# A change to a kernel

A Trainium2 kernel in raw Bass. Each change is traced through the code before it is run; then its result is given, and at the end why.

## The inputs

From the reference program:

~~~python
kernel_name = 'mk_flamingo_gated_d2_seqx_r4_70f2af'
~~~

The reference program's inputs, by name, type and shape:

~~~text
x: float32 [4, 512, 256]
ctx_1024: float32 [4, 64, 256]
mask_1x1xSxS2_ik0: int32 [1, 1, 512, 64]
g_xattn: float32 [2]
g_ffn: float32 [2]
L0_xattn_Wq: float32 [256, 256]
L0_xattn_Wk: float32 [256, 256]
L0_xattn_Wv: float32 [256, 256]
L0_xattn_Wo: float32 [256, 256]
L0_ffn_Wr: float32 [256, 8]
L0_ffn_br: float32 [8]
L0_ffn_W1: float32 [8, 256, 1024]
L0_ffn_b1: float32 [8, 1024]
L0_ffn_W2: float32 [8, 1024, 512]
L0_ffn_b2: float32 [8, 512]
L0_ffn_W3: float32 [8, 512, 256]
L0_ffn_b3: float32 [8, 256]
L1_xattn_Wq_w: float32 [256, 256]
L1_xattn_Wq_b: float32 [256]
L1_xattn_Wk_w: float32 [256, 256]
L1_xattn_Wk_b: float32 [256]
L1_xattn_Wv_w: float32 [256, 256]
L1_xattn_Wv_b: float32 [256]
L1_xattn_Wo_w: float32 [256, 256]
L1_xattn_Wo_b: float32 [256]
L1_ffn_gate_w: float32 [2, 256]
L1_ffn_w1: float32 [2, 256, 1024]
L1_ffn_b1: float32 [2, 1024]
L1_ffn_w2: float32 [2, 1024, 256]
L1_ffn_b2: float32 [2, 256]
L1_ffn_sw1: float32 [256, 1024]
L1_ffn_sb1: float32 [1024]
L1_ffn_sw2: float32 [1024, 256]
L1_ffn_sb2: float32 [256]
~~~

## The kernel

This version passes the check below. Parts that the changes do not touch are left out, as marked.

~~~python
import numpy as np
from contextlib import ExitStack
import concourse.bass as bass
from concourse import mybir
F32 = mybir.dt.float32
F32R = mybir.dt.float32r
BF16 = mybir.dt.bfloat16
I32 = mybir.dt.int32
ALU = mybir.AluOpType
ACT = mybir.ActivationFunctionType
AX = mybir.AxisListType
B, S, D = 4, 512, 256
# ... lines 13 to 15 left out
P = 128
T = B * S
# ... lines 18 to 22 left out
E0, F1, F2 = 8, 1024, 512
E1, FH = 2, 1024
M1, M2, MH = F1 // P, F2 // P, FH // P
SLOT = 256
HALVES = SLOT // P
SLOTS0 = T // SLOT + E0 - 1
# ... lines 29 to 34 left out
BITS = 4
HIDDEN_BANKS = (2, 3, 6, 7)
DRAIN_UNITS = 3
def f32(ap):
    return ap.bitcast(F32)
# ... lines 40 to 88 left out
def sigmoid_attention(nc, k, io):
    QUADS = PAIRS // C
    NORMS = [(0, 0), (1, 0), (2, 0), (3, 0), (0, 1), (1, 1), (2, 1), (3, 1)]
    NTH = {n: i for i, n in enumerate(NORMS)}
# ... lines 93 to 95 left out
    ctx = ExitStack()
    with ctx:
        def sb(name, shape, dt=F32):
            return ctx.enter_context(nc.sbuf_tensor(f"a_{name}", shape, dt))
        def sem(name):
            k["spent"].append(nc.alloc_semaphore(name=f"a_{name}"))
            return k["spent"][-1]
# ... lines 103 to 132 left out
        bn_ok, mv_ok, rs_ok, ln_step = sem("bn_ok"), sem("mv_ok"), sem("rs_ok"), sem("ln_step")
        n1_ok, t1_done, th1_ok, tl1_ok = (sem(n) for n in ("n1_ok", "t1_done", "th1_ok", "tl1_ok"))
# ... lines 135 to 137 left out
        y_done, y_used, lg_done, lg_ok = (sem(n) for n in ("y_done", "y_used", "lg_done", "lg_ok"))
# ... lines 139 to 173 left out
        def _(pool):
# ... lines 175 to 216 left out
            for q in range(1, LAST):
                b, kind = NORMS[q]
# ... lines 219 to 235 left out
        def _(act):
# ... lines 237 to 239 left out
            def q_hi(b):
                act.wait_ge(q_done, b + 1)
                if b >= 2:
                    act.wait_ge(s_done, PAIRS * (b - 1))
                nc.scalar.activation(qT_hi[:, b % 2], ps[:, 2:4, :], ACT.Copy).then_inc(qh_ok, 1)
# ... lines 245 to 285 left out
            def spread(j):
                for a in range(2):
                    r = slice(2 * HD * j, 2 * HD * (j + 1))
                    nc.scalar.activation(kz_hi[r, :, :, j, a, :].rearrange("p c b n -> p (c b) n"),
                                         kT[r].rearrange("p c b n -> p (c b) n"), ACT.Copy, scale=odd[r, a:a + 1]).then_inc(kzh_ok, 1)
# ... lines 291 to 320 left out
        def _(dve):
            def statistics(b, kind):
                q = NTH[b, kind]
                if kind == 0:
                    for i in range(TB):
                        last = nc.vector.bn_stats(ln_st[:, i, :], k["x"][:, b * TB + i, :])
                    last.then_inc(bn_ok, 1)
                dve.wait_ge(bn_ok, 3 * q + 1)
                for i in range(TB):
                    last = nc.vector.bn_aggr(ln_mv[:, q, i, :], ln_st[:, i, :])
                last.then_inc(bn_ok, 1)
                dve.wait_ge(bn_ok, 3 * q + 2)
                nc.vector.tensor_scalar(ln_var[:], ln_mv[:, q, :, 1], EPS, None, ALU.add).then_inc(bn_ok, 1)
                dve.wait_ge(bn_ok, 3 * q + 3)
                nc.vector.tensor_scalar(ln_rstd[:, q].bitcast(I32), ln_var[:].bitcast(I32), -0.5, float(RSQRT_SEED),
                                        ALU.mult, ALU.add).then_inc(mv_ok, 1)
                dve.wait_ge(mv_ok, q + 1)
                if kind or not b:
                    normalise_on_vector(nc, dve, ln_mv[:, q], ln_var[:], last_tmp[:], ln_rstd[:, q], ln_shift[:, q], last_step,
                                        b + kind).then_inc(rs_ok, 1)
            def norm_1(b):
                dve.wait_ge(x_ld[b], 16)
                statistics(b, 0)
# ... lines 344 to 448 left out
        def _(pe):
            def input_T(b):
                if b:
                    pe.wait_ge(n1_ok, b)
                    pe.wait_ge(tl1_ok, b)
                else:
                    pe.wait_ge(n0_ok, 2)
                if b >= 3:
                    pe.wait_ge(th2_ok, b - 2)
                for c in range(C):
                    for i in range(TB):
                        last = nc.tensor.transpose(ps[:, c, i * P:(i + 1) * P], xq[:, i, c * P:(c + 1) * P], k["ident"][:])
                last.then_inc(t1_done, 1)
# ... lines 462 to 493 left out
                        last = nc.tensor.transpose(ps[:, c, i * P:(i + 1) * P], k["xn"][:, b * TB + i, c * P:(c + 1) * P], k["ident"][:])
# ... lines 495 to 551 left out
            for s in range(B + 1):
# ... lines 553 to 563 left out
                if 2 <= s < B:
                    pe.wait_ge(tl1_ok, min(s + 2, B))
# ... lines 566 to 582 left out
def softmax_attention(nc, k, io):
    NORMS = [(0, 0), (1, 0), (2, 0), (3, 0), (0, 1), (1, 1), (2, 1), (3, 1)]
    NTH = {n: i for i, n in enumerate(NORMS)}
# ... lines 586 to 592 left out
    ctx = ExitStack()
    with ctx:
        def sb(name, shape, dt=F32):
            return ctx.enter_context(nc.sbuf_tensor(f"s_{name}", shape, dt))
        def sem(name):
            return ctx.enter_context(nc.semaphore(f"s_{name}"))
# ... lines 599 to 621 left out
        bn_ok, mv_ok, rs_ok, ln_step = sem("bn_ok"), sem("mv_ok"), sem("rs_ok"), sem("ln_step")
        n1_ok, t1_done, th1_ok, tl1_ok = (sem(n) for n in ("n1_ok", "t1_done", "th1_ok", "tl1_ok"))
# ... lines 624 to 628 left out
        y_done, y_used, lg_done, lg_ok = (sem(n) for n in ("y_done", "y_used", "lg_done", "lg_ok"))
        fb_ld, f1_ld, f2_ld = sem("fb_ld"), [sem(f"f1_ld{h}") for h in range(2)], [sem(f"f2_ld{h}") for h in range(2)]
        f1h_ok, f1l_ok, f2h_ok, f2l_ok = (sem(n) for n in ("f1h_ok", "f1l_ok", "f2h_ok", "f2l_ok"))
        u_hb, u_relu, u_hh, u_hl, u_y, u_used = (sem(n) for n in ("u_hb", "u_relu", "u_hh", "u_hl", "u_y", "u_used"))
        WQ, WO = range(2)
        ps = k["ps"]
        kb_ld, ctxh_ok, ctxl_ok, kwh_ok, kwl_ok, kp_done, kT_ok, kzh_ok, kzl_ok, vp_done, vz_ok = (
# ... lines 636 to 641 stand in the diff
        plain = pT[:].rearrange("p j n -> p (j n)")
        kT, kT_hi = (plain[:, a * B * C * KEYS:(a + 1) * B * C * KEYS] for a in range(2))
# ... lines 644 to 652 left out
        block = ctx.enter_context(nc.Block(no_gpsimd_drain=True))
        @block.sync
        def _(sp):
            sp.dma_start(bk[:], io["bk"]).then_inc(kb_ld, 16)
            sp.dma_start(bv[:], io["bv"]).then_inc(kb_ld, 16)
            sp.wait_ge(bo0, 1)
            sp.dma_start(bo[0:1, :], io["bo"]).then_inc(c_ld, 16)
            sp.dma_start(mask_i[:], io["mask"]).then_inc(c_ld, 16)
            sp.dma_start(rw[:], io["rw"][1]).then_inc(c_ld, 16)
            sp.dma_start(bq[:], io["bq"]).then_inc(fb_ld, 16)
            sp.dma_start(k["fb1"][:], io["fb1"]).then_inc(fb_ld, 16)
# ... lines 664 to 670 left out
        def _(pool):
            def gather(b):
                for t in range(b * TB, (b + 1) * TB):
                    pool.indirect_dma_start(out=k["xn"][:, t, :], out_offset=None, in_=k["ys0"],
                                            in_offset=bass.IndirectOffsetOnAxis(ap=k["back0"][:, t:t + 1], axis=0)).then_inc(yg_ok[b], 16)
            def spread(b):
                for c in range(C):
                    last = nc.gpsimd.tensor_tensor(kz_lo[:, b, c].rearrange("p (h n) -> p h n", n=KEYS),
                                                   by_head(f32(kT_lo))[:, b * C + c:b * C + c + 1, :].to_broadcast([P, HPC, KEYS]),
# ... lines 680 to 692 stand in the diff
                if n < NT:
                    pool.wait_ge(mx_ok, n + 1)
                    nc.gpsimd.tensor_tensor(sc[:, n % 3], sc[:, n % 3], top[:, n % 2, :, None].to_broadcast([P, HEADS, KEYS]),
                                            ALU.subtract).then_inc(sub_ok, 1)
# ... lines 697 to 700 left out
                if 1 <= n < B:
                    spread(n)
                if n in W1_AT:
                    h = W1_AT.index(n)
                    pool.wait_ge(f1h_ok, h + 1)
                    nc.gpsimd.tensor_tensor(sw1_lo(h), f32(sw1_lo(h)), f32(sw1_hi(h)), ALU.subtract).then_inc(f1l_ok, 1)
            for h in range(2):
                pool.wait_ge(f2h_ok, h + 1)
                nc.gpsimd.tensor_tensor(sw2_lo(h), f32(sw2_lo(h)), f32(sw2_hi(h)), ALU.subtract).then_inc(f2l_ok, 1)
        @block.scalar
        def _(act):
            def norm(b, kind, out, done):
                q = NTH[b, kind]
                act.wait_ge(rs_ok, q + 1)
# ... lines 715 to 718 left out
            def norm_1(b):
                if b:
                    act.wait_ge(t1_done, b)
                norm(b, 0, xq, n1_ok)
            def transposed_hi(b, done, ok):
                act.wait_ge(done, b + 1)
                nc.scalar.activation(k["xT_hi"][:, :, b * S:(b + 1) * S], ps[:, 0:2, :], ACT.Copy).then_inc(ok, 1)
            def q_hi(b):
                act.wait_ge(q_done, b + 1)
                if b >= 2:
                    act.wait_ge(s_done, TB * (b - 1))
                for m in range(C):
                    last = nc.scalar.activation(qT_hi[:, b % 2, m], ps[:, 2 + m, :], ACT.Identity, bias=bq[:, m:m + 1])
                last.then_inc(qh_ok, 1)
# ... lines 733 to 755 left out
            for h in range(HPC):
                nc.scalar.activation(of_head(kz_hi, h), by_head(kT_hi), ACT.Copy, scale=k["head_rows"][:, h:h + 1]).then_inc(kzh_ok, 1)
# ... lines 758 to 769 stand in the diff
                    q_hi(b + 1)
                if r == 3 and 0 <= b - 1 < B:
# ... lines 772 to 787 left out
                if r == 1 and b + 2 < B:
                    norm_1(b + 2)
                if r == 2 and 0 <= b - 2 < B:
                    norm(b - 2, 1, k["xn"][:, (b - 2) * TB:(b - 1) * TB, :], n2_ok)
                if r == 3 and b + 2 < B:
                    transposed_hi(b + 2, t1_done, th1_ok)
# ... lines 794 to 797 left out
                        nc.scalar.activation(sw2_hi(h), f32(sw2_lo(h)), ACT.Copy).then_inc(f2h_ok, 1)
                if n in FIRST:
# ... lines 800 to 806 stand in the diff
                last.then_inc(bn_ok, 1)
                dve.wait_ge(bn_ok, 3 * q + 1)
# ... lines 809 to 814 stand in the diff
                nc.vector.tensor_scalar(ln_rstd[:, q].bitcast(I32), ln_var[:].bitcast(I32), -0.5, float(RSQRT_SEED),
                                        ALU.mult, ALU.add).then_inc(mv_ok, 1)
# ... lines 817 to 823 stand in the diff
                                               in1=xb, op0=ALU.mult, op1=ALU.add).then_inc(xa_ok, 1)
                if b == 0:
# ... lines 826 to 832 stand in the diff
                                        f32(k["xT_hi"][:, :, b * S:(b + 1) * S]), ALU.subtract).then_inc(tl, 1)
            def q_lo(b):
                dve.wait_ge(qh_ok, b + 1)
                for m in range(C):
                    last = nc.vector.scalar_tensor_tensor(out=qT_lo[:, b % 2, m], in0=ps[:, 2 + m, :], scalar=bq[:, m:m + 1],
                                                          in1=f32(qT_hi[:, b % 2, m]), op0=ALU.add, op1=ALU.subtract)
# ... lines 839 to 857 left out
            def residual(b):
                dve.wait_ge(y_done, b + 1)
                xb = k["x"][:, b * TB:(b + 1) * TB, :]
                nc.vector.scalar_tensor_tensor(out=xb, in0=ps[:, 0:2, :].rearrange("p a (t d) -> p (a t) d", d=D), scalar=k["tg"][:, 1:2],
                                               in1=xb, op0=ALU.mult, op1=ALU.add).then_inc(y_used, 1)
                dve.wait_ge(y_used, b + 1)
# ... lines 864 to 867 left out
            def hidden(u):
                if u:
                    dve.wait_ge(u_y, HALVES * u)
                for m in range(MH):
# ... lines 872 to 875 left out
                    nc.vector.tensor_tensor(uh_lo[:, m], u32[:, m % TB, :], f32(uh_hi[:, m]), ALU.subtract).then_inc(u_hl, 1)
            def add_shared(u):
                for t in range(HALVES):
                    dve.wait_ge(u_y, HALVES * u + t + 1)
                    x_tile = k["x"][:, u * HALVES + t, :]
# ... lines 881 to 883 left out
            nc.vector.tensor_tensor(ctx_lo.rearrange("p c b t n -> p (c b) t n"),
                                    k["ctx_raw"][:].rearrange("p c b n -> p (c b) n")[:, :, None, :].to_broadcast([P, C * B, 2, KEYS]),
                                    f32(ctx_hi.rearrange("p c b t n -> p (c b) t n")), ALU.subtract).then_inc(ctxl_ok, 1)
            for w in range(2):
                dve.wait_ge(kwh_ok, w + 1)
                nc.vector.tensor_tensor(kw_lo[:, w], w_raw[:, w], f32(kw_hi[:, w]), ALU.subtract).then_inc(kwl_ok, 1)
            for w in range(2):
                dve.wait_ge(wh_ok, w + 1)
                nc.vector.tensor_tensor(w_lo[:, w], w_raw[:, 2 + w], f32(w_hi[:, w]), ALU.subtract).then_inc(wl_ok, 1)
# ... lines 893 to 897 left out
            nc.vector.tensor_tensor(rw_lo[:], rw[:], f32(rw_hi[:]), ALU.subtract).then_inc(cst_ok, 1)
            nc.vector.tensor_tensor(bo_lo[:], bo[:], f32(bo_hi[:]), ALU.subtract).then_inc(cst_ok, 1)
            nc.vector.tensor_copy(ones_r[:].rearrange("p (a n) -> p a n", a=2), cap[:, 0:1, :].to_broadcast([P, 2, KEYS])).then_inc(cst_ok, 1)
            dve.wait_ge(cst_ok, 6)
# ... lines 902 to 910 stand in the diff
                src = value_rows(b).rearrange("p (j a d) -> p j a d", a=2, d=HD)
                for a in range(2):
                    r = slice(a * KEYS, (a + 1) * KEYS)
# ... lines 914 to 920 stand in the diff
            dve.wait_ge(cap_ok, 2)
            for n in range(TICKS):
                b, r = divmod(n, TB)
                if n < NT:
# ... lines 925 to 938 stand in the diff
                    if b + 2 < B:
                        transposed_lo(b + 2, th1_ok, tl1_ok)
                    if 0 <= b - 1 < B:
                        dve.wait_ge(oh_ok, b)
                        nc.vector.tensor_tensor(oT_lo[:], ps[:, 2:4, :], f32(oT_hi[:]), ALU.subtract).then_inc(ol_ok, 1)
# ... lines 944 to 950 left out
        def _(pe):
            def input_T(b):
                pe.wait_ge(n1_ok, b + 1)
                if b:
                    pe.wait_ge(tl1_ok, b)
                for c in range(C):
                    for i in range(TB):
                        last = nc.tensor.transpose(ps[:, c, i * P:(i + 1) * P], xq[:, i, c * P:(c + 1) * P], k["ident"][:])
                last.then_inc(t1_done, 1)
            def q_proj(b):
                pe.wait_ge(tl1_ok, b + 1)
# ... lines 962 to 1017 left out
                        last = nc.tensor.transpose(ps[:, c, i * P:(i + 1) * P], k["xn"][:, b * TB + i, c * P:(c + 1) * P], k["ident"][:])
# ... lines 1019 to 1042 left out
            def second_layer(u):
                pe.wait_ge(f2l_ok, 2)
                for t in range(HALVES):
                    if u:
                        pe.wait_ge(u_used, HALVES * (u - 1) + t + 1)
# ... lines 1048 to 1059 left out
            for m in range(C):
                for c in range(C):
                    w = slice(m * P, (m + 1) * P)
# ... lines 1063 to 1075 stand in the diff
            pe.wait_ge(cst_ok, 6)
            pe.wait_ge(kzh_ok, HPC)
            scores(0)
            for n in range(TICKS):
# ... lines 1080 to 1091 left out
                if r == 0:
                    if b + 1 < B:
                        q_proj(b + 1)
                    if 0 <= b - 2 < B:
                        pe.wait_ge(tl1_ok, min(b + 2, B))
# ... lines 1097 to 1099 left out
                if r == 1 and 0 <= b - 3 < B:
                    if b == 3:
                        pe.wait_ge(y_used, b - 1)
                    logits(b - 3)
                if r == 2 and b + 2 < B:
                    if b >= 2:
                        pe.wait_ge(y_used, b - 1)
# ... lines 1107 to 1109 left out
                if r == 3 and 0 <= b - 2 < B:
                    pe.wait_ge(tl1_ok, min(b + 3, B))
                    pe.wait_ge(y_used, b - 1)
# ... lines 1113 to 1123 left out
def routing_steps(nc, k, L, sb, sem):
    E = E1 if L else E0
# ... lines 1126 to 1139 left out
    over = sb("over", [P, E, T // SLOT])
    slots = sb("slots", [P, E])
# ... lines 1142 to 1148 left out
        sem(n) for n in ("r_chain", "consts", "oh_ok", "pre_ok", "pos_ok", "scat", "meta_ok"))
# ... lines 1150 to 1152 left out
    def on_pool(pool, meanwhile):
# ... lines 1154 to 1166 left out
        for t in range(NT):
            pool.indirect_dma_start(out=xs, out_offset=bass.IndirectOffsetOnAxis(ap=pos[:, t:t + 1], axis=0),
                                    in_=k["xn"][:, t, :], in_offset=None).then_inc(scat, 16)
# ... lines 1170 to 1174 left out
    def on_dve(dve, between=lambda step: None):
# ... lines 1176 to 1187 left out
        if L:
            link(nc.vector.tensor_reduce(top[:], lg[:], AX.X, ALU.max))
            nc.vector.tensor_tensor(eq[:], lg[:], top[:, :, None].to_broadcast([P, NT, E]), ALU.subtract).then_inc(exp_step, 1)
# ... lines 1191 to 1226 left out
def slots_of(nc, eng, meta, e, most):
    word = eng.value_load(meta[0:1, bass.ds(e, 1)], min_val=0, max_val=(((E0 << BITS) + most) << BITS) + most)
    why = "the table is built with these bounds"
    n0 = nc.s_assert_within(eng.snap(word & ((1 << BITS) - 1)), 0, most - 1, skip_runtime_bounds_check_because=why)
    n1 = nc.s_assert_within(eng.snap((word >> BITS) & ((1 << BITS) - 1)), 0, most, skip_runtime_bounds_check_because=why)
    v = nc.s_assert_within(eng.snap(word >> 2 * BITS), 0, E0, skip_runtime_bounds_check_because=why)
    return n0, n1, v
def experts_phase(nc, k, io):
    BL = M1 + M2
    ctx = ExitStack()
    with ctx:
        def sb(name, shape, dt=F32):
            return ctx.enter_context(nc.sbuf_tensor(f"e_{name}", shape, dt))
        def sem(name):
            return ctx.enter_context(nc.semaphore(f"e_{name}"))
        w1_raw, w2_raw, w3_raw = sb("w1_raw", [P, M1, C, P]), sb("w2_raw", [P, M2, M1, P]), sb("w3_raw", [P, M2, D])
        w1_hi, w2_hi, w3_hi = sb("w1_hi", [P, M1, C, P], F32R), sb("w2_hi", [P, M2, M1, P], F32R), sb("w3_hi", [P, M2, D], F32R)
        w1_lo, w2_lo, w3_lo = sb("w1_lo", [P, M1, C, P], F32R), sb("w2_lo", [P, M2, M1, P], F32R), sb("w3_lo", [P, M2, D], F32R)
# ... lines 1245 to 1265 stand in the diff
        ps, meta, xs, ys = k["ps"], k["meta0"], k["xs0"], k["ys0"]
        vz = k["vz"]
# ... lines 1268 to 1271 left out
        step, over = sb("r_step", [P, UNITS]), sb("r_over", [P, E0, UNITS])
        slots, some, ends, seen, ones, word = (sb(n, [P, w]) for n, w in (
            ("r_slots", E0), ("r_some", E0), ("r_ends", E0 + 1), ("r_prior", E0 + 1), ("r_ones", E0), ("r_word", E0)))
        spare, count = sb("r_spare", [P, E0]), sb("r_count", [P, SLOTS0 + 1])
        past, rowf = sb("r_past", [P, SLOTS0 + 1, E0]), sb("r_rowf", [P, SLOTS0 + 1])
        rows = sb("r_rows", [1, SLOTS0 + 1], I32)
        skip, visit, visit_ok = sb("r_skip", [P, SLOTS0 + 1, E0]), sb("r_visit", [1, SLOTS0 + 1], I32), sem("visit_ok")
        bounds, posy = sb("r_bounds", [P, E0]), sb("r_posy", [P, NT])
        after, gone = sb("r_after", [P, NT, E0]), sb("r_gone", [P, NT])
        consts, r_link, r_oh_ok, r_ranked, r_pos_ok, meta_ok, rows_ok = (
            sem(n) for n in ("consts", "r_link", "r_oh_ok", "r_ranked", "r_pos_ok", "meta_ok", "rows_ok"))
        CONSTS = UNITS + SLOTS0 + 1 + E0 + 4
# ... lines 1284 to 1296 stand in the diff
                        cols = slice(h * M2 // 2, (h + 1) * M2 // 2)
                        sp.dma_start(w2_raw[:, cols], io["W2"][bass.ds(e * P, P), cols]).then_inc(w2_ld[h], 16)
                    sp.wait_ge(w3l_ok, v + 1)
                    sp.dma_start(w3_raw[:], io["W3"][bass.ds(e * P, P)]).then_inc(w3_ld, 16)
                sp.end_ifs()
# ... lines 1302 to 1307 stand in the diff
            sp.wait_ge(fw_st, 16 * 2 * (E1 + 1))
        @block.gpsimd
        def _(pool):
            def bucket_of(s):
                block = pool.value_load(rows[0:1, bass.ds(s, 1)], min_val=0, max_val=E0 * UNITS)
                return xs[bass.ds(block * SLOT, SLOT), :].rearrange("(t p) d -> p t d", p=P)
            def result_of(s):
                return ys[bass.ds((s + 1) * SLOT, SLOT), :].rearrange("(t p) d -> p t d", p=P)
            def slot(s, e=None):
                pool.wait_ge(gt_done, s + 1)
                pool.dma_start(xg[:], bucket_of(s + 1)).then_inc(xg_ld, 16)
                pool.wait_ge(y_used, HALVES * s + HALVES)
                if e is not None:
                    pool.dma_start(b3e[:], io["b3"][:, bass.ds(e * D, D)]).then_inc(b3_ld, 16)
                pool.dma_start(result_of(s - 1), yo[:]).then_inc(y_st, 16)
            for j in range(UNITS):
                nc.gpsimd.memset(step[:, j:j + 1], float(j * SLOT)).then_inc(consts, 1)
            nc.gpsimd.memset(ones[:], 1.0).then_inc(consts, 1)
            nc.gpsimd.memset(ends[:, 0:1], 0.0).then_inc(consts, 1)
            nc.gpsimd.memset(seen[:, 0:1], 0.0).then_inc(consts, 1)
            nc.gpsimd.memset(meta[:], 0).then_inc(consts, 1)
            for e in range(E0):
                nc.gpsimd.memset(bounds[:, e:e + 1], float((e + 1) * T)).then_inc(consts, 1)
            for j in range(SLOTS0 + 1):
                nc.gpsimd.memset(count[:, j:j + 1], float(j)).then_inc(consts, 1)
            pool.wait_ge(r_pos_ok, 1)
            for t in range(LAST * TB, NT):
                pool.indirect_dma_start(out=xs, out_offset=bass.IndirectOffsetOnAxis(ap=k["pos0"][:, t:t + 1], axis=0),
                                        in_=k["xn"][:, t, :], in_offset=None).then_inc(k["scat0"], 16)
            nc.clear_and_free_semaphores(k["spent"])
            nc.gpsimd.memset(warm[:], 0.0).then_inc(zero_ok, 1)
            nc.gpsimd.memset(yo[:], 0.0).then_inc(zero_ok, 1)
            pool.dma_start(b3e[:], io["b3"][:, 0:D]).then_inc(b3_ld, 16)
            pool.wait_ge(zero_ok, 2)
            pool.dma_start(ys[0:SLOT, :].rearrange("(t p) d -> p t d", p=P), yo[:]).then_inc(y_st, 16)
            pool.wait_ge(rows_ok, 1)
            pool.wait_ge(k["scat0"], 16 * NT)
            pool.dma_start(xg[:], bucket_of(0)).then_inc(xg_ld, 16)
            pool.wait_ge(meta_ok, 3)
            with pool.Fori(0, E0) as e:
                n0, n1, v = slots_of(nc, pool, meta, e, SLOTS0)
                with pool.If(n0 < n1):
                    slot(n0, e)
                    with pool.If(n0 + 1 < n1):
                        with pool.Fori(n0 + 1, n1) as s:
                            slot(s)
                    pool.end_ifs()
# ... lines 1355 to 1361 stand in the diff
                for m in range(BL):
                    act.wait_ge(hb_done, s * BL + m + 2)
                    act.wait_ge(hl_ok, s * BL + m + 1)
                    nc.scalar.activation(h32[:, m % RING], ps[:, HIDDEN_BANKS[m % RING], 0:SLOT], ACT.Gelu,
                                         bias=be[:, m:m + 1]).then_inc(gelu_ok, 1)
                    if v is not None and m in W2_AT:
                        i = W2_AT.index(m)
                        if i % 2 == 0:
                            act.wait_ge(w2_ld[i // 2], 16 * v + 16)
                        nc.scalar.activation(w2_hi[:, i], w2_raw[:, i], ACT.Copy).then_inc(w2h_ok, 1)
                    if v is not None and m == W3_AT:
                        act.wait_ge(w3_ld, 16 * v + 16)
                        act.wait_ge(y_done, (s + 1) * HALVES + 1)
                        nc.scalar.activation(w3_hi[:], w3_raw[:], ACT.Copy).then_inc(w3h_ok, 1)
                    if m == M1 - 1:
# ... lines 1377 to 1380 left out
            act.sem_inc(gelu_ok, RING)
# ... lines 1382 to 1384 left out
            def first_weights(v):
                act.wait_ge(w1_ld, 16 * v + 16)
# ... lines 1387 to 1389 left out
            act.wait_ge(zero_ok, 1)
            first_weights(0)
            transposed(0)
            act.wait_ge(meta_ok, 3)
            with act.Fori(0, E0) as e:
# ... lines 1395 to 1401 stand in the diff
                            slot(s)
                    act.end_ifs()
# ... lines 1404 to 1406 left out
        def _(dve):
            def transposed(s):
                dve.wait_ge(gh_ok, s + 1)
                nc.vector.tensor_tensor(gT_lo[:], ps[:, 0, :].rearrange("p (c n) -> p c n", c=C), f32(gT_hi[:]),
                                        ALU.subtract).then_inc(gl_ok, 1)
            def finish(s, loads):
                dve.wait_ge(b3_ld, 16 * loads)
                dve.wait_ge(y_st, 16 * s + 16)
                for t in range(HALVES):
                    dve.wait_ge(y_done, HALVES * s + t + 2)
                    nc.vector.tensor_tensor(yo[:, t], ps[:, 4 + t, 0:D], b3e[:], ALU.add).then_inc(y_used, 1)
            def slot(s, v, first):
                for m in range(BL):
                    n = s * BL + m
                    dve.wait_ge(gelu_ok, n + 1 + RING)
                    nc.vector.tensor_copy(h_hi[:, m], h32[:, m % RING]).then_inc(hh_ok, 1)
                    dve.wait_ge(hh_ok, n + 1)
# ... lines 1424 to 1439 stand in the diff
                nonlocal links
                links += 1
                ins.then_inc(r_link, 1)
# ... lines 1443 to 1451 left out
            link(nc.vector.tensor_reduce(slots[:], over[:], AX.X, ALU.add))
            link(nc.vector.tensor_scalar(some[:], slots[:], 0.0, None, ALU.is_gt))
            link(nc.vector.tensor_tensor_scan(ends[:, 1:E0 + 1], ones[:], slots[:], 0.0, ALU.mult, ALU.add))
# ... lines 1455 to 1462 left out
            link(nc.vector.tensor_scalar(spare[:], slots[:], -1.0, float(UNITS), ALU.mult, ALU.add))
            link(nc.vector.tensor_tensor(past[:], count[:, :, None].to_broadcast([P, SLOTS0 + 1, E0]),
                                         ends[:, None, 1:E0 + 1].to_broadcast([P, SLOTS0 + 1, E0]), ALU.is_ge))
            link(nc.vector.tensor_tensor(skip[:], past[:], spare[:, None, :].to_broadcast([P, SLOTS0 + 1, E0]), ALU.mult))
# ... lines 1467 to 1469 left out
            link(nc.vector.tensor_tensor(past[:], past[:], some[:, None, :].to_broadcast([P, SLOTS0 + 1, E0]), ALU.mult))
# ... lines 1471 to 1480 left out
            def first_weights(v):
                dve.wait_ge(w1_ld, 16 * v + 16)
                nc.vector.tensor_copy(w1_hi[:, 0:Q1], w1_raw[:, 0:Q1]).then_inc(w1q_ok, 1)
                for h in range(W1Q):
                    if h:
                        dve.wait_ge(w1h_ok, (W1Q - 1) * v + h)
                    else:
# ... lines 1488 to 1508 stand in the diff
        def _(pe):
            def transpose_slot(s):
                pe.wait_ge(xg_ld, 16 * s + 16)
                for c in range(C):
                    for t in range(HALVES):
# ... lines 1514 to 1516 left out
            def slot(s, v):
                pe.wait_ge(gl_ok, s + 1)
                for m in range(M1):
                    if m % Q1 == 0:
                        pe.wait_ge(w1l_ok, W1Q * v + m // Q1 + 2)
                    pe.wait_ge(gelu_ok, s * BL + m + 1)
                    for c in range(C):
                        last = mm3(nc, ps[:, HIDDEN_BANKS[m % RING], 0:SLOT], w1_hi[:, m, c], w1_lo[:, m, c], gT_hi[:, c], gT_lo[:, c], c == 0, c == C - 1)
                    last.then_inc(hb_done, 1)
                transpose_slot(s + 1)
                for m in range(M2):
                    pe.wait_ge(gelu_ok, s * BL + M1 + m + 1)
                    out = ps[:, HIDDEN_BANKS[m % RING], 0:SLOT]
                    if m == 0:
                        pe.wait_ge(w2h_ok, v * M2 + 1)
                        for j in range(M1):
                            pe.wait_ge(hl_ok, s * BL + j + 1 + RING)
                            nc.tensor.matmul(out, w2_hi[:, m, j], h_hi[:, j], start=j == 0, stop=False)
                            nc.tensor.matmul(out, w2_hi[:, m, j], h_lo[:, j], start=False, stop=False)
                    pe.wait_ge(w2l_ok, (v + 1) * M2 + m + 1)
# ... lines 1537 to 1542 left out
                pe.wait_ge(w3l_ok, v + 2)
                pe.wait_ge(y_used, HALVES * s + 2)
                for j in range(M2):
                    pe.wait_ge(hl_ok, s * BL + M1 + j + 1 + RING)
# ... lines 1547 to 1551 left out
            pe.sem_inc(hb_done, 1)
            pe.sem_inc(y_done, HALVES + 1)
# ... lines 1554 to 1566 left out
def last_ffn_phase(nc, k, io, out):
# ... lines 1568 to 1570 left out
    ctx = ExitStack()
    with ctx:
        def sb(name, shape, dt=F32):
            return ctx.enter_context(nc.sbuf_tensor(f"f_{name}", shape, dt))
        def sem(name):
            return ctx.enter_context(nc.semaphore(f"f_{name}"))
# ... lines 1577 to 1581 left out
        xn = k["xn"][:].rearrange("p t d -> p (t d)")
        xg = xn[:, 12 * D:14 * D].rearrange("p (t d) -> p t d", t=HALVES)
        yo = xn[:, 14 * D:16 * D].rearrange("p (t d) -> p t d", t=HALVES)
        r1_hi, r1_lo = sb("w1_hi", [P, E1, C, FH], F32R), sb("w1_lo", [P, E1, C, FH], F32R)
        r2_hi, r2_lo = (sb(n, [P, 2, FH], F32R) for n in ("w2_hi", "w2_lo"))
# ... lines 1587 to 1601 left out
        RING = len(HIDDEN_BANKS)
# ... lines 1603 to 1605 left out
        b_ld, wh_ok, wl_ok, xg_ld, y_st, got, x_ok, o_st = (
            sem(n) for n in ("b_ld", "wh_ok", "wl_ok", "xg_ld", "y_st", "got", "x_ok", "o_st"))
# ... lines 1608 to 1610 left out
        relu_ok, hh_ok, hl_ok, y_done, y_used = (sem(n) for n in ("relu_ok", "hh_ok", "hl_ok", "y_done", "y_used"))
        ps, meta, xs, ys = k["ps"], k["meta1"], k["xs1"], k["ys1"]
        HALF = [(f, which, h) for f, which in ((0, 1), (1, 1), (0, 0), (1, 0)) for h in range(2)]
        route = routing_steps(nc, k, 1, sb, sem)
        block = ctx.enter_context(nc.Block(no_gpsimd_drain=True))
# ... lines 1616 to 1619 left out
        def _(sp):
            for n, (f, which, h) in enumerate(HALF):
# ... lines 1622 to 1624 left out
                if n == 1:
                    sp.dma_start(b2[:].rearrange("p f d -> p (f d)"), io["fb2"]).then_inc(b_ld, 16)
# ... lines 1627 to 1631 left out
        def _(pool):
            def slot(s):
                pool.wait_ge(gt_done, s + 1)
                pool.dma_start(xg, xs[bass.ds((s + 1) * SLOT, SLOT), :].rearrange("(t p) d -> p t d", p=P)).then_inc(xg_ld, 16)
# ... lines 1636 to 1641 left out
            for e in range(E1):
                n0, n1, _ = slots_of(nc, pool, meta, e, SLOTS1)
# ... lines 1644 to 1658 left out
        def _(act):
# ... lines 1660 to 1679 left out
            for e in range(E1):
                n0, n1, _ = slots_of(nc, act, meta, e, SLOTS1)
# ... lines 1682 to 1689 left out
        def _(dve):
# ... lines 1691 to 1711 left out
            def constant_hidden(e):
                rb_w = rb[:, e * MH:(e + 1) * MH, None].to_broadcast([P, MH, P])
                link(nc.vector.tensor_copy(rb_hi[:], rb_w))
                nc.vector.tensor_tensor(rb_lo[:], rb_w, f32(rb_hi[:]), ALU.subtract).then_inc(rb_ok, 1)
            def add_shared(q, t, x_tile):
                dve.wait_ge(y_done, HALVES * q + t + 1)
                nc.vector.scalar_tensor_tensor(out=x_tile, in0=ps[:, 4 + t, 0:D], scalar=k["tg"][:, 3:4], in1=x_tile,
                                               op0=ALU.mult, op1=ALU.add).then_inc(y_used, 1)
# ... lines 1720 to 1722 left out
            dve.sem_inc(hl_ok, RING)
            dve.sem_inc(y_used, 2)
            route.dve(dve)
            for u in range(PB):
                hidden(u, lambda m: weights_lo(u * MH // 2 + m // 2) if m % 2 else None)
                if u == PB - 1:
                    dve.wait_ge(b_ld, 16)
# ... lines 1730 to 1743 left out
            for e in range(E1):
                n0, n1, _ = slots_of(nc, dve, meta, e, SLOTS1)
                with dve.If(n0 < n1):
                    with dve.Fori(n0, n1) as s:
                        hidden(s + PB)
                        transposed(s + 1)
                        dve.wait_ge(y_st, 16 * s + 16)
                        for t in range(HALVES):
                            dve.wait_ge(y_done, HALVES * (s + PB) + t + 1)
                            nc.vector.tensor_tensor(yo[:, t], ps[:, 4 + t, 0:D], row[:, e], ALU.add).then_inc(y_used, 1)
                dve.end_ifs()
            for u in range(DONE + PB, UNITS):
                hidden(u - DONE + n1)
                if u >= UNITS - 2:
                    dve.wait_ge(y_used, (u - DONE + n1) * HALVES + 2)
# ... lines 1759 to 1765 left out
            dve.wait_ge(y_used, (UNITS - DONE + n1) * HALVES + 2)
            dve.sem_inc(x_ok, 1)
        @block.tensor
        def _(pe):
            def transpose_slot(s):
                pe.wait_ge(xg_ld, 16 * s + 16)
# ... lines 1772 to 1776 left out
            def unit(q, f, xh, xl, between=lambda: None):
# ... lines 1778 to 1784 left out
                for t in range(HALVES):
                    pe.wait_ge(y_used, HALVES * q + t + 1)
                    r = slice(t * P, (t + 1) * P)
                    for j in range(MH):
                        if t == 0:
                            pe.wait_ge(hl_ok, q * MH + j + 1 + RING)
# ... lines 1791 to 1809 left out
            for e in range(E1):
                n0, n1, _ = slots_of(nc, pe, meta, e, SLOTS1)
# ... lines 1812 to 1816 left out
            with pe.Fori(DONE + PB, UNITS) as u:
                shared(u + n1 - DONE, u)
def build(nc, io, out):
    ctx = ExitStack()
    with ctx:
        def sb(name, shape, dt=F32):
            return ctx.enter_context(nc.sbuf_tensor(name, shape, dt))
        k = {
            "ps": ctx.enter_context(nc.psum_tensor("psum", [P, 8, 512], F32)),
            "x": sb("x_res", [P, NT, D]),
            "xn": sb("x_norm", [P, NT, D]),
# ... lines 1828 to 1835 left out
            "meta0": sb("meta0", [1, E0 + 2], I32), "meta1": sb("meta1", [1, E1 + 1], I32),
        }
        k["spent"] = []
        table = k["lg1"][:].rearrange("p t e -> p (t e)")
# ... lines 1840 to 1846 stand in the diff
            k[n] = nc.dram_tensor(n, (rows, D), F32, kind="Internal").ap()
        with ExitStack() as inner:
            def isb(name, shape, dt=F32):
                return inner.enter_context(nc.sbuf_tensor(name, shape, dt))
            k["zeros"] = isb("zeros", [P, 1024 // P * D])
            k["xT_hi"], k["xT_lo"] = isb("xT_hi_0", [P, C, T], F32R), isb("xT_lo_0", [P, C, T], F32R)
            sigmoid_attention(nc, k, io)
        k["kz_hi"], k["kz_lo"] = (sb(n, [P, B, C, HPC * KEYS], F32R) for n in ("kz_hi", "kz_lo"))
        k["vz"] = sb("vz", [P, B, PAIRS, 2 * HD])
        experts_phase(nc, k, io)
# ... lines 1857 to 1862 left out
        softmax_attention(nc, k, io)
        last_ffn_phase(nc, k, io, out)
def kernel(**inputs):
# ... lines 1866 to 1903 left out
    io = dict(ap)
# ... lines 1905 to 1907 left out
        io[n] = ap[n].to_broadcast([P, ap[n].shape[1]])
    build(nc, io, out.rearrange(rows, b=B, p=P))
    r = run_bass_kernel_spmd(nc, [{f"in_{n}": v for n, v in arrays.items()}], core_ids=[0])
    return r.results[0]["out_0"].reshape(B, S, D)
~~~

## The check

Each version is built for the chip and then run in the instruction-level simulator with its race detector on. The run must end, and the outputs must be finite and agree with the reference within bounds. A version can fail by a data race, a semaphore race, a deadlock, NaN or inf, wrong values, a read of memory that it has not written, or a refusal by the build. The simulator fills memory that was never written with NaN and refuses most reads of bytes that still belong to an earlier tile.

## Change 1, to the kernel above

~~~diff
--- before.py
+++ after.py
@@ -636,6 +636,7 @@
             sem(n) for n in ("kb_ld", "ctxh_ok", "ctxl_ok", "kwh_ok", "kwl_ok", "kp_done", "kT_ok", "kzh_ok", "kzl_ok",
                              "vp_done", "vz_ok"))
         kTh_ok, kTl_ok = sem("kTh_ok"), sem("kTl_ok")
+        gate, gate_ok = sb("gate", [P, 1]), sem("gate_ok")
         bk, bv = sb("bk", [P, C]), sb("bv", [P, D])
         ctx_hi, ctx_lo = (k[n][:, 0, T // 2:].rearrange("p (c b t n) -> p c b t n", c=C, b=B, t=2) for n in ("xT_hi", "xT_lo"))
         kw_hi, kw_lo = (k[n][:, 1, T // 2:].rearrange("p (w c d) -> p w c d", w=2, c=C) for n in ("xT_hi", "xT_lo"))
@@ -680,13 +681,18 @@
                                                    k["head_rows"][:, :, None].to_broadcast([P, HPC, KEYS]), ALU.mult)
                 last.then_inc(kzl_ok, 1)
             nc.gpsimd.memset(bo[:], 0.0).then_inc(bo0, 1)
+            slots = pool.value_load(k["meta0"][0:1, E0 + 1:E0 + 2], min_val=1, max_val=SLOTS0)
+            pool.wait_ge(k["y0_st"], slots * 16 + 32)
+            nc.gpsimd.memset(gate[:], 0.0).then_inc(gate_ok, 1)
+            pool.wait_ge(gate_ok, 1)
             gather(0)
             pool.wait_ge(yg_ok[0], 16 * TB)
             gather(1)
+            pool.wait_ge(rs_ok, 1)
+            pool.wait_ge(kTl_ok, 1)
+            spread(0)
             pool.wait_ge(yg_ok[1], 16 * TB)
             gather(2)
-            pool.wait_ge(tl1_ok, 1)
-            spread(0)
             pool.wait_ge(yg_ok[2], 16 * TB)
             gather(3)
             for n in range(NT + 1):
@@ -758,12 +764,12 @@
             norm_1(0)
             transposed_hi(0, t1_done, th1_ok)
             norm_1(1)
+            act.wait_ge(fb_ld, 32)
+            q_hi(0)
+            transposed_hi(1, t1_done, th1_ok)
             for h in range(2):
                 act.wait_ge(f1_ld[h], 16)
                 nc.scalar.activation(sw1_hi(h), f32(sw1_lo(h)), ACT.Copy).then_inc(f1h_ok, 1)
-            act.wait_ge(fb_ld, 32)
-            q_hi(0)
-            transposed_hi(1, t1_done, th1_ok)
             for n in range(TICKS):
                 b, r = divmod(n, TB)
                 if r == 1 and b + 1 < B:
@@ -800,7 +806,7 @@
                     hidden(FIRST[n])
         @block.vector
         def _(dve):
-            def statistics(b, kind):
+            def sums(b, kind):
                 q = NTH[b, kind]
                 for i in range(TB):
                     last = nc.vector.bn_stats(ln_st[:, i, :], k["x"][:, b * TB + i, :])
@@ -809,6 +815,8 @@
                 for i in range(TB):
                     last = nc.vector.bn_aggr(ln_mv[:, q, i, :], ln_st[:, i, :])
                 last.then_inc(bn_ok, 1)
+            def norm_chain(b, kind):
+                q = NTH[b, kind]
                 dve.wait_ge(bn_ok, 3 * q + 2)
                 nc.vector.tensor_scalar(ln_var[:], ln_mv[:, q, :, 1], EPS, None, ALU.add).then_inc(bn_ok, 1)
                 dve.wait_ge(bn_ok, 3 * q + 3)
@@ -817,7 +825,7 @@
                 dve.wait_ge(mv_ok, q + 1)
                 normalise_on_vector(nc, dve, ln_mv[:, q], ln_var[:], ln_tmp[:], ln_rstd[:, q], ln_shift[:, q], ln_step, q).then_inc(rs_ok, 1)
                 dve.wait_ge(rs_ok, q + 1)
-            def norm_1(b):
+            def add_rows(b):
                 dve.wait_ge(yg_ok[b], 16 * TB)
                 xb = k["x"][:, b * TB:(b + 1) * TB, :]
                 nc.vector.scalar_tensor_tensor(out=xb, in0=k["xn"][:, b * TB:(b + 1) * TB, :], scalar=k["tg"][:, 2:3],
@@ -826,7 +834,7 @@
                     dve.wait_ge(kTh_ok, 1)
                     nc.vector.tensor_tensor(kT_lo, kT, kT_hi, ALU.subtract).then_inc(kTl_ok, 1)
                 dve.wait_ge(xa_ok, b + 1)
-                statistics(b, 0)
+                sums(b, 0)
             def transposed_lo(b, th, tl):
                 dve.wait_ge(th, b + 1)
                 nc.vector.tensor_tensor(k["xT_lo"][:, :, b * S:(b + 1) * S], ps[:, 0:2, :],
@@ -902,9 +910,11 @@
             nc.vector.tensor_scalar(cap[:], mask_i[:], 0.0, HUGE - MASKED, ALU.not_equal, ALU.mult).then_inc(cap_ok, 1)
             dve.wait_ge(cap_ok, 1)
             nc.vector.tensor_scalar(cap[:], cap[:], MASKED, None, ALU.add).then_inc(cap_ok, 1)
-            norm_1(0)
-            norm_1(1)
+            add_rows(0)
+            norm_chain(0, 0)
+            add_rows(1)
             transposed_lo(0, th1_ok, tl1_ok)
+            norm_chain(1, 0)
             dve.wait_ge(kb_ld, 32)
             dve.wait_ge(vp_done, B)
             for b in range(B):
@@ -914,7 +924,6 @@
                     last = nc.vector.tensor_tensor(vz[r, b, :, a * HD:(a + 1) * HD], src[r, :, a, :],
                                                    bv[r, :].rearrange("p (j a d) -> p j a d", a=2, d=HD)[:, :, a, :], ALU.add)
                 last.then_inc(vz_ok, 1)
-            norm_1(2)
             dve.wait_ge(fb_ld, 32)
             q_lo(0)
             transposed_lo(1, th1_ok, tl1_ok)
@@ -925,14 +934,17 @@
                     bounded(n)
                 if 1 <= n < NT + 1:
                     reciprocals(n - 1)
-                if r == 0 and 1 <= b < B - 2:
-                    norm_1(b + 2)
+                if r == 0 and b + 2 < B:
+                    add_rows(b + 2)
+                if r == 1 and b + 2 < B:
+                    norm_chain(b + 2, 0)
                 if r == 1:
                     if b + 1 < B:
                         q_lo(b + 1)
                     if 0 <= b - 2 < B:
                         residual(b - 2)
-                        statistics(b - 2, 1)
+                        sums(b - 2, 1)
+                        norm_chain(b - 2, 1)
                 if r == 2 and 0 <= b - 3 < B:
                     logits(b - 3)
                 if r == 3:
@@ -1063,13 +1075,13 @@
                     last = mm3(nc, ps[:, 2 + m, 0:B * KEYS], kw_hi[:, 0, c, w], kw_lo[:, 0, c, w],
                                ctx_hi[:, c, :, 0, :], ctx_lo[:, c, :, 0, :], c == 0, c == C - 1)
             last.then_inc(kp_done, 1)
+            input_T(0)
             pe.wait_ge(kwl_ok, 2)
             for b in range(B):
                 for c in range(C):
                     last = mm3(nc, value_rows(b), ctx_hi[:, c, b].rearrange("p t n -> p (t n)"),
                                ctx_lo[:, c, b].rearrange("p t n -> p (t n)"), kw_hi[:, 1, c, :], kw_lo[:, 1, c, :], c == 0, c == C - 1)
                 last.then_inc(vp_done, 1)
-            input_T(0)
             pe.wait_ge(kT_ok, 1)
             q_proj(0)
             input_T(1)
@@ -1245,21 +1257,23 @@
         W1Q = 4
         Q1 = M1 // W1Q
         W2_AT = (5,M1-1,M1,M1+1)
+        W2_LOW_AT = {M1 - 1: (0, 1), M1: (2,), M1 + 1: (3,)}
         W3_AT = M1 + 2
         FINISH_AT = M1+1
         RING = len(HIDDEN_BANKS)
         w2_ld = [sem(f"w2_ld{h}") for h in range(2)]
-        b12, b3e = sb("b12", [P, E0 * BL]), sb("b3e", [P, D])
+        b3e = sb("b3e", [P, D])
         b3_ld, zero_ok, w1q_ok, fw_st = sem("b3_ld"), sem("zero_ok"), sem("w1q_ok"), sem("fw_st")
         warm = sb("warm", [P, 2])
-        be = sb("be", [P, BL])
+        be, be_next = sb("be", [P, BL]), sb("be_next", [P, BL])
         be_ok = sem("be_ok")
         xg = sb("xg", [P, HALVES, D])
         gT_hi, gT_lo = sb("gT_hi", [P, C, SLOT], F32R), sb("gT_lo", [P, C, SLOT], F32R)
         h32 = sb("h32", [P, RING, SLOT])
         h_hi, h_lo = sb("h_hi", [P, BL, SLOT], F32R), sb("h_lo", [P, BL, SLOT], F32R)
         yo = sb("yo", [P, HALVES, D])
-        b_ld, w1_ld, w3_ld, xg_ld, y_st = (sem(n) for n in ("b_ld", "w1_ld", "w3_ld", "xg_ld", "y_st"))
+        b_ld, w1_ld, w3_ld, xg_ld = (sem(n) for n in ("b_ld", "w1_ld", "w3_ld", "xg_ld"))
+        y_st = k["y0_st"]
         w1h_ok, w1l_ok, w2h_ok, w2l_ok, w3h_ok, w3l_ok = (sem(n) for n in ("w1h_ok", "w1l_ok", "w2h_ok", "w2l_ok", "w3h_ok", "w3l_ok"))
         gt_done, gh_ok, gl_ok, hb_done = (sem(n) for n in ("gt_done", "gh_ok", "gl_ok", "hb_done"))
         gelu_ok, hh_ok, hl_ok, y_done, y_used = (sem(n) for n in ("gelu_ok", "hh_ok", "hl_ok", "y_done", "y_used"))
@@ -1284,13 +1298,14 @@
         block = ctx.enter_context(nc.Block(no_gpsimd_drain=True))
         @block.sync
         def _(sp):
-            sp.dma_start(b12[:], io["b12"]).then_inc(b_ld, 16)
             sp.wait_ge(meta_ok, 3)
             with sp.Fori(0, E0) as e:
                 n0, n1, v = slots_of(nc, sp, meta, e, SLOTS0)
                 with sp.If(n0 < n1):
                     sp.wait_ge(w1l_ok, v * W1Q + 1)
                     sp.dma_start(w1_raw[:], io["W1"][bass.ds(e * P, P)]).then_inc(w1_ld, 16)
+                    sp.wait_ge(be_ok, v + 1)
+                    sp.dma_start(be_next[:], io["b12"][:, bass.ds(e * BL, BL)]).then_inc(b_ld, 16)
                     sp.wait_ge(xg_ld, 16)
                     for h in range(2):
                         sp.wait_ge(w2l_ok, v * M2 + (h + 1) * M2 // 2)
@@ -1302,6 +1317,8 @@
             visits = sp.value_load(meta[0:1, E0:E0 + 1], min_val=1, max_val=E0)
             sp.wait_ge(w1l_ok, visits * W1Q + 1)
             sp.dma_start(w1_raw[:], io["W1"][0:P]).then_inc(w1_ld, 16)
+            sp.wait_ge(be_ok, visits + 1)
+            sp.dma_start(be_next[:], io["b12"][:, 0:BL]).then_inc(b_ld, 16)
             for which in range(2):
                 for f in range(E1 + 1):
                     sp.dma_start(k["fw"][which, f], io["fw"][which, f]).then_inc(fw_st, 16)
@@ -1355,7 +1372,6 @@
                 pool.end_ifs()
             pool.wait_ge(y_used, HALVES * n1 + HALVES)
             pool.dma_start(result_of(n1 - 1), yo[:]).then_inc(y_st, 16)
-            pool.wait_ge(y_st, n1 * 16 + 32)
         @block.scalar
         def _(act):
             def slot(s, v=None):
@@ -1395,7 +1411,7 @@
                 n0, n1, v = slots_of(nc, act, meta, e, SLOTS0)
                 with act.If(n0 < n1):
                     nc.scalar.activation(warm[:, 1:2], warm[:, 0:1], ACT.Gelu)
-                    act.wait_ge(be_ok, v + 1)
+                    act.wait_ge(be_ok, v + 2)
                     slot(n0, v)
                     with act.If(n0 + 1 < n1):
                         with act.Fori(n0 + 1, n1) as s:
@@ -1424,16 +1440,16 @@
                     nc.vector.tensor_tensor(h_lo[:, m], h32[:, m % RING], f32(h_hi[:, m]), ALU.subtract).then_inc(hl_ok, 1)
                     if m == FINISH_AT and not first:
                         finish(s, v + 2)
-                    if first and m in W2_AT:
-                        i = W2_AT.index(m)
-                        dve.wait_ge(w2h_ok, v * M2 + i + 1)
-                        nc.vector.tensor_tensor(w2_lo[:, i], w2_raw[:, i], f32(w2_hi[:, i]), ALU.subtract).then_inc(w2l_ok, 1)
+                    if first:
+                        for i in W2_LOW_AT.get(m, ()):
+                            dve.wait_ge(w2h_ok, v * M2 + i + 1)
+                            nc.vector.tensor_tensor(w2_lo[:, i], w2_raw[:, i], f32(w2_hi[:, i]), ALU.subtract).then_inc(w2l_ok, 1)
                     if first and m == W3_AT:
                         dve.wait_ge(w3h_ok, v + 1)
                         nc.vector.tensor_tensor(w3_lo[:], w3_raw[:], f32(w3_hi[:]), ALU.subtract).then_inc(w3l_ok, 1)
                     if m == M1 - 1:
                         transposed(s + 1)
-            for start, by in ((hl_ok, RING), (w1l_ok, 1), (w2l_ok, M2), (w3l_ok, 1)):
+            for start, by in ((hl_ok, RING), (w1l_ok, 1), (w2l_ok, M2), (w3l_ok, 1), (be_ok, 1)):
                 dve.sem_inc(start, by)
             links = 0
             def link(ins):
@@ -1488,21 +1504,24 @@
                         dve.wait_ge(w1q_ok, v + 1)
                     w = slice(h * Q1, (h + 1) * Q1)
                     nc.vector.tensor_tensor(w1_lo[:, w], w1_raw[:, w], f32(w1_hi[:, w]), ALU.subtract).then_inc(w1l_ok, 1)
+            def biases(v):
+                dve.wait_ge(b_ld, 16 * v + 16)
+                nc.vector.tensor_copy(be[:], be_next[:]).then_inc(be_ok, 1)
             first_weights(0)
             transposed(0)
             finish(0, 1)
-            dve.wait_ge(b_ld, 16)
+            biases(0)
             with dve.Fori(0, E0) as e:
                 n0, n1, v = slots_of(nc, dve, meta, e, SLOTS0)
                 with dve.If(n0 < n1):
-                    dve.wait_ge(gelu_ok, n0 * BL + RING)
-                    nc.vector.tensor_copy(be[:], b12[:, bass.ds(e * BL, BL)]).then_inc(be_ok, 1)
                     slot(n0, v, True)
                     with dve.If(n0 + 1 < n1):
                         with dve.Fori(n0 + 1, n1) as s:
                             slot(s, v, False)
                     dve.end_ifs()
                     first_weights(v + 1)
+                    dve.wait_ge(gelu_ok, n1 * BL + RING)
+                    biases(v + 1)
                     finish(n1, v + 2)
                 dve.end_ifs()
         @block.tensor
@@ -1840,7 +1859,7 @@
         k["r_rank"] = table[:, 0:E0]
         k["r_seen"], k["r_base"] = (table[:, a:a + E0 // 2].bitcast(BF16) for a in (E0, 2 * E0))
         k["back0"] = k["pos1"]
-        k["scat0"] = ctx.enter_context(nc.semaphore("scat0"))
+        k["scat0"], k["y0_st"] = (ctx.enter_context(nc.semaphore(n)) for n in ("scat0", "y0_st"))
         k["wa_ld"], k["ctx_ld"] = (ctx.enter_context(nc.semaphore(n)) for n in ("wa_ld", "ctx_ld"))
         k["fw"] = nc.dram_tensor("fw", (2, E1 + 1, P, 2 * FH), F32, kind="Internal").ap()
         for n, rows in (("xs0", E0 * T + SLOT), ("ys0", (SLOTS0 + 2) * SLOT), ("xs1", (SLOTS1 + 1) * SLOT), ("ys1", (SLOTS1 + 1) * SLOT)):
~~~

### Trace

1. Hunks in order.
 - Softmax: `gate`, `gate_ok` added.
 - Pool: `value_load` of `meta0[E0+1]`, a wait on `y0_st`, a gate memset, and `spread(0)` moved before `gather(2)` with waits `rs_ok` 1 and `kTl_ok` 1 in place of `tl1_ok` 1.
 - Act: `q_hi(0)` and `transposed_hi(1)` before the two sw1 casts.
 - DVE: `statistics` split into `sums` and `norm_chain`; `norm_1` becomes `add_rows`; prologue and ticks reordered.
 - PE: `input_T(0)` (banks 0, 1) before the value projection.
 - Experts: `W2_LOW_AT`; `b12` replaced by `be_next`; `y_st` becomes `k["y0_st"]`; SP bias loads; pool's final `y_st` wait removed; Act waits `be_ok` v+2; `biases` on DVE; `be_ok` starts at 1.
 - Build: `y0_st` allocated.

2. Bias chain, v=0. `(be_ok, 1)` puts `be_ok` at 1. SP `wait_ge(be_ok, v + 1)` passes at 1, loads `be_next`, `b_ld`=16. DVE `biases(0)` waits 16, copies, `be_ok`=2. Act `wait_ge(be_ok, v + 2)` needs 2. For v=1 SP waits for 2, so the copy that read `be_next` has completed; `b_ld`=32. DVE `biases(1)` waits 32, after `gelu_ok >= n1*BL + RING`, so every Gelu reading `be` is done.
 Last, V visits: SP waits `be_ok` V+1, which `biases(V-1)` gives, and loads columns 0:BL; `b_ld`=16V+16, exactly what `biases(V)` waits for. No DMA into `be_next` outlives the phase. Two loads never share `b_ld` in flight, since the next one waits for the copy.

3. Can the Gelu wait before `biases(v+1)` block? DVE has issued all twelve `hl_ok` of slot n1-1 and, through `finish` at m=9 or the earlier prologue or post-visit `finish`, the `y_used` that PE needs. Act's Gelus need `hb_done` and `hl_ok`, plus w2/w3 loads already issued and, before the w3 cast, `y_done`. `first_weights(v+1)` waits for `w1_ld`, which SP issues at the next visit after `w1l_ok >= 4(v+1)+1`, the value already left by `first_weights(v)`... for visit v+1 SP needs 1 + 4(v+1), reached when `first_weights(0..v)` are done. No cycle.

4. `W2_LOW_AT`: DVE at m=7 waits `w2h_ok` 4v+1 and 4v+2. Act gives those at m=5 and m=7; its m=7 Gelu needs `hl_ok` for m=3 (RING offset). PE's first layer-2 block (hidden index 8) needs `w2l_ok` 4(v+1)+1, given at m=7 before DVE turns to m=8. i=2 at m=8 precedes PE's need at index 10; i=3 at m=9 precedes index 11. Four increments per visit remain, and `w2_lo[0]` is written later than before, never earlier. SP's two-half waits 4v+2 and 4v+4 still match.

5. `y0_st` total: 16 for the zero block, 16 for each of n slots, 16 for the last result, thus 16n+32. The softmax pool waits `slots * 16 + 32`, the full total. Each store after the zero block follows `y_used` of a `finish` that waited `y_st >= 16*s + 16`, so no intermediate wait is met by a mixture. Is `meta0[E0+1]` the slot count? `meta0` already has E0+2 words, E0 being the visits, and `meta_ok` reaches 3; its writer is among left-out lines. The memset gives it at least a written value. The printed lines do not decide its meaning; width and `meta_ok` 3 agree with a slot count.

6. Removed wait: the last DMA reads `yo` with nothing waiting in that phase, and `yo` is freed. The DMA page of the Trainium skill (DMA: Bandwidth & Descriptors) says that only the full semaphore increment shows completion. Pool's later wait orders the DRAM `ys0` gathers through `gate_ok`. It does not order other engines' early writes over the old `yo` bytes. Where is `yo`? The nine weight tensors take 3 x 28672 = 86016 bytes; with b3e, small ones, xg 2048, gT 4096, h32 4096 and h 24576, `yo` starts near 122000 from the phase base. The printed `isb` size gives 16384 for each xT tensor; if the later pair stands first on that base, softmax tensors begin no earlier than 32768, and the relevant one lies at most about 89 KB into them. The allocation lines are left out, so whether an early-written tensor or a late one (behind a gathered `x`) is there cannot be settled. This stays open as the main risk.

7. Other DMAs ending the phase: `fw_st` waited, w1 by `first_weights`, xg by the last `transposed`, b3e by `finish(n1)`. Only the `yo` store is open.

8. DVE counters. `sums(0)`: `bn_ok` 1, 2; chain: 3. `sums(1)`: waits 4, gives 5. `transposed_lo(0)`, then `norm_chain(1)` waits 5 and gives 6. Tick 0: `add_rows(2)` uses 7, 8; tick 1 chain gives 9. Tick 4: `add_rows(3)`, tick 5 chain gives 12. Tick 9 (b=2, r=1): `sums(0,1)`, q=4, waits 13. Order follows q, and `ln_st` is never overwritten before its `bn_aggr` is waited for. `ln_var` and `ln_tmp` are used by one chain at a time, closed by `rs_ok`.

9. Does a later `rs_ok` starve Act? Act `norm_1(2)` is in tick 1 and needs `rs_ok` 3. DVE's tick 1 chain depends on tick 0 softmax work, which Act issues earlier. Act's tick 1 `q_hi(1)` needs PE's q_proj(1), which needs `tl1_ok` 2, given before the ticks. PE's `input_T(2)` is at r=2. No circle. DVE's `q_lo(1)` stands after the chain, and Act's `q_hi(1)` stands before `norm_1(2)`.

10. PE move: `input_T(0)` waits `n1_ok` 1, which needs `rs_ok` 1, `xa_ok`, and `kTh_ok` from `kp_done`, issued before it. DVE asks `vp_done` only after `transposed_lo(0)`, so no cycle in the printed lines. Banks: in the earlier order DVE read `value_rows` after banks 0 and 1 had been transposed into and drained, so those rows are not in banks 0 or 1; kp is in banks 2 and 3. The value matmuls read ctx and kw in the T//2 half of xT; transposes 0 and 1 write columns below 1024, and transpose 2 comes at tick 3.

11. Act move: `q_hi(0)` needs q_proj(0), which needs `tl1_ok` 1; `transposed_hi(1)` needs t1_done 2; neither needs sw1. Pool's `f1h_ok` waits lie in the ticks. `spread(0)` reads `kT_lo`, closed by `kTl_ok` 1. That increment is in `add_rows(0)`, which of the gathers needs only `gather(0)`; `gather(1)` is already issued. The gate is four bytes, a legal pool memset.

12. Weighing: all printed counts close. The riskiest new access is the gather from `ys0`, closed by `pool.wait_ge(k["y0_st"], slots * 16 + 32)`. The remaining danger is the overlap of the in-flight `yo` read with softmax buffers, a possible data race, and next the meaning of `meta0[E0+1]`. Neither is shown to fail; the forecast is a pass with reserve.

Verdict before the run: it passes the check (chance of passing: 66 in 100).

### Result

The version failed with a data race.

~~~text
RaceCondition: Single-core race (core 0)
WRITE(s_bv) without proper synchronization with prior op READ(e_yo) that updates y0_st to 224, but this WRITE only waited on y0_st >= 208. Both are SDMA packets (numbered per (queue, engine) ring, over the whole run, in the order their producers registered them): prior is packets on SWDGE queue 0 (qPoolDynamic) engines 0,1,2,3,4,5,6,7,8,9,10,11,12,13,14,15 (#49 on engine 0); current is packets on HWDGE queue of SP (qSPDynamicHW) engines 0,1,2,3,4,5,6,7,8,9,10,11,12,13,14,15 (#78 on engine 0): different DMA queues, and nothing but a waited semaphore orders packets across queues. Remedy: wait th [cut]
Prior Instruction I-1773 :  PL DMACopy out=[dt.float32@ys0_set:R[Pool_tmp_1771][[256, 128], [32768, 2], [1, 256]], R64[Pool_bcreg1_lo:Pool_bcreg1_hi]] in=[dt.float32@e_yo_set:[[512, 128], [256, 2], [1, 256]], R64[Pool_bcreg1_lo:Pool_bcreg1_hi]] queue=qPoolDynamic mode=Copy oob_is_err=True cce_op=AluOpType.bypass single_packet=False ant_dge_precooked=False  update:S[y0_st]+=16
Current Instruction I-2749 :  SP DMACopy out=[dt.float32@s_bv_set:[[256, 128], [1, 256]]] in=[dt.float32@in_bv_set:[[0, 128], [1, 256]]] queue=qSPDynamicHW mode=Copy oob_is_err=True cce_op=AluOpType.bypass single_packet=False ant_dge_precooked=True  update:S[s_kb_ld]+=16
~~~

## Trying a fix

Step 6 found this: `s_bv`, loaded by SP, lies over `e_yo` while the last store still reads it. 224 is the store's full count; 208 is all that `finish(n1)` waited for. SP needs the full `y0_st` wait before the `bv` load; restoring the phase-end wait would undo the overlap.

~~~diff
--- before.py
+++ after.py
@@ -656,4 +656,6 @@
         def _(sp):
             sp.dma_start(bk[:], io["bk"]).then_inc(kb_ld, 16)
+            slots = sp.value_load(k["meta0"][0:1, E0 + 1:E0 + 2], min_val=1, max_val=SLOTS0)
+            sp.wait_ge(k["y0_st"], slots * 16 + 32)
             sp.dma_start(bv[:], io["bv"]).then_inc(kb_ld, 16)
             sp.wait_ge(bo0, 1)
~~~

With 12 slots SP now waits for 224 before it writes `bv`, and its later loads stand behind the same wait. The store depends on no softmax work, so no cycle arises. Two risks remain: `yo` is twice as large as `bv`, so a tensor from left-out lines may share its bytes and be written by another engine, and `meta0[E0 + 1]` may hold something other than the slot count. A pass is more likely than not. Chance of passing: 70 in 100.

The patched version passed the check.

Step 6 had only left the overlap of the `yo` read open; that `s_bv` lies there comes from the message. The run confirms that the full count, waited for on SP, cures the reported race, and it reports no other; the patched version was not run on a chip. The overlap is kept except that the `bv` load and the SP loads after it now wait for the last store. Whether those later loads need that is not shown. The writer of `meta0[E0 + 1]` stands in left-out lines; that the run ended without the race shows only that the word gave the right count for these inputs. Issuing `bv` from Pool behind its existing wait is another place, untested.

## Why change 1 failed

The rule comes from the message and from the DMA page of the Trainium skill: as the message puts it, nothing but a waited semaphore orders packets across queues, and by the page only the full semaphore increment shows completion. Before the change `pool.wait_ge(y_st, n1 * 16 + 32)` stood inside the expert phase and protected the softmax loads, likely through the block boundary.

A chip could be harmed: `bv` values could be stored into the last slot's rows of `ys0`.

The trace in hindsight. Step 6 reached the right place but left the matter open, and step 12 turned that into a pass with "Neither is shown to fail". Step 12 also put the `ys0` gather first, although step 6 had named the open `yo` read as the main risk.

No step asked which softmax instructions run with no wait. The printed SP block answers it for SP: `sp.dma_start(bk[:], …)` and `sp.dma_start(bv[:], …)` stand before `sp.wait_ge(bo0, 1)`. Even `bo0` is incremented before Pool's `y0_st` wait, so `bo`, `mask_i` and `rw` were not held back either. Step 5 had the total, 16n + 32, and the `16*s + 16` of `finish`, but did not put s = n beside the total: the strongest `y_st` wait outside Pool stops one store short.

The address of `bv` is not printed, yet a freed buffer still being read, followed by unguarded loads in the next phase, should have weighed against a pass. The patched version adds the missing wait on SP, the engine that issues the `bv` load; the `bk` load still stands before it.

To carry over. When a DMA's completion wait moves out of the phase that frees its SBUF source, list the next phase's writes over those bytes on every engine and queue. A wait on one engine orders that engine's later instructions, and those of another engine that wait for a semaphore raised behind it. A writer outside these needs its own wait or another order, such as a later packet in the same ring, whose write comes after an earlier packet's read.
